# A change to a kernel

A Trainium2 kernel in raw Bass. Each change is traced through the code before it is run; then its result is given, and at the end why.

## The inputs

From the reference program:

~~~python
kernel_name = 'mk_seq_preln_d1_jaxref_r8_be3f04'
_drawn_inputs = setup_inputs
def setup_inputs(seed: int=0):
    np.random.seed(seed)
    _w = jnp.asarray
    def _L0_attn_setup():
        import jax, jax.numpy as jnp
        import numpy as np
        D_INNER, DT_RANK, D_STATE = (256, 64, 16)
        B_SZ, L = (2, 128)
        key = jax.random.key(seed)
        ks = jax.random.split(key, 4)
        x = jax.random.normal(ks[0], (B_SZ, L, D_INNER), dtype=jnp.float32)
        W_xproj = jax.random.normal(ks[1], (DT_RANK + 2 * D_STATE, D_INNER), dtype=jnp.float32) * (1.0 / np.sqrt(D_INNER))
        W_dt = jax.random.normal(ks[2], (D_INNER, DT_RANK), dtype=jnp.float32) * (1.0 / np.sqrt(DT_RANK))
        b_dt = jax.random.normal(ks[3], (D_INNER,), dtype=jnp.float32) * 0.01
        A_log = jnp.log(jnp.broadcast_to(jnp.arange(1, D_STATE + 1, dtype=jnp.float32), (D_INNER, D_STATE)))
        D = jnp.ones((D_INNER,), dtype=jnp.float32)
        return {'x': x, 'W_xproj': W_xproj, 'W_dt': W_dt, 'b_dt': b_dt, 'A_log': A_log, 'D': D}
    _L0_attn_in = _L0_attn_setup()
    def _L0_ffn_setup():
        import jax, jax.numpy as jnp
        import numpy as np
        B, S, D_IN, D_OUT, E = (4, 128, 256, 256, 32)
        MASK_DENSITY = 0.3
        THRESH = 0.5
        key = jax.random.key(seed)
        k_x, k_w, k_m, k_r = jax.random.split(key, 4)
        x = jax.random.normal(k_x, (B, S, D_IN), dtype=jnp.float32)
        bound = np.sqrt(1.0 / D_IN) * np.sqrt(3.0)
        weight = jax.random.uniform(k_w, (D_OUT, D_IN), minval=-bound, maxval=bound, dtype=jnp.float32)
        scale = jnp.ones((D_OUT,), dtype=jnp.float32)
        expert_masks = (jax.random.uniform(k_m, (E, D_OUT, D_IN)) < MASK_DENSITY).astype(jnp.float32)
        router_w = 0.01 * jax.random.normal(k_r, (E, D_IN), dtype=jnp.float32)
        return {'x': x, 'weight': weight, 'scale': scale, 'expert_masks': expert_masks, 'router_w': router_w}
    _L0_ffn_in = _L0_ffn_setup()
    _d = {'L0_attn_x': _L0_attn_in['x'], 'L0_attn_W_xproj': _L0_attn_in['W_xproj'], 'L0_attn_W_dt': _L0_attn_in['W_dt'], 'L0_attn_b_dt': _L0_attn_in['b_dt'], 'L0_attn_A_log': _L0_attn_in['A_log'], 'L0_attn_D': _L0_attn_in['D'], 'L0_ffn_weight': _L0_ffn_in['weight'], 'L0_ffn_scale': _L0_ffn_in['scale'], 'L0_ffn_expert_masks': _L0_ffn_in['expert_masks'], 'L0_ffn_router_w': _L0_ffn_in['router_w']}
    _x0 = _d['L0_attn_x']
    _d['L0_attn_x'] = jax.random.normal(jax.random.fold_in(jax.random.key(seed), 1), (2, 1024, 256), dtype=_x0.dtype)
    del _x0
    return _d
def setup_inputs(seed=0):
    import zlib
    import numpy as np
    out = dict(_drawn_inputs(seed))
    spreads = {'L0_attn_D': (1.0, 0.2), 'L0_ffn_scale': (1.0, 0.2)}
    factors = {'L0_attn_b_dt': 8.0}
    for name, (base, spread) in spreads.items():
        noise = np.random.default_rng([zlib.crc32(name.encode()), seed]).standard_normal(out[name].shape)
        drawn = base * np.exp(spread * noise) if base else spread * noise
        out[name] = jnp.asarray(drawn.astype(out[name].dtype))
    for name, factor in factors.items():
        out[name] = (out[name] * factor).astype(out[name].dtype)
    return out
~~~

## The kernel

This version passes the check below. Parts that the changes do not touch are left out, as marked.

~~~python
import concourse.bass as bass
from concourse import mybir
from contextlib import ExitStack
P = 128
B, L, D = 2, 1024, 256
R, N = 64, 16
E = 32
T = B * L
TB = T // P
LB = L // P
DH = D // P
HC = 512
LH = L // HC
M = 64
TILES = 64
# ... lines 16 to 21 left out
HELD = 6
POOL_STATES = (2, 5, 8, 11, 14)
GROUPS = B * DH
TURNS = GROUPS * N
MASK_FROM = N + 4
SPAN = 2 * D + 2 - D
SKIP = 2 * T
EPS = 1e-5
C_ID, C_TRI, C_ONE, C_RE, C_TILE, C_GO, C_TOK, C_END = 0, 128, 256, 384, 416, 480, 992, 1008
def selective_scan_then_routed_ternary_ffn(nc, x, w_xproj, w_dt, b_dt, a_log, d_skip,
                                           weight, scale, masks, router_w, consts, out):
    fp32, fp16, bf16 = mybir.dt.float32, mybir.dt.float16, mybir.dt.bfloat16
    i32 = mybir.dt.int32
    ALU, ACT, AX = mybir.AluOpType, mybir.ActivationFunctionType, mybir.AxisListType
# ... lines 36 to 38 left out
    with ctx:
        def sb(name, shape, dt=fp32):
            return ctx.enter_context(nc.sbuf_tensor(name, shape, dt))
        def sem(name):
            return ctx.enter_context(nc.semaphore(name))
        cst = sb("cst", [P, C_END])
# ... lines 45 to 47 left out
        tri_bf = sb("tri_bf", [P, P], bf16)
        ones_bf = sb("ones_bf", [P, P], bf16)
        pick = sb("pick", [96, E], bf16)
        x_sb = sb("x_sb", [P, TB, D])
        xn = sb("xn", [P, TB, D])
# ... lines 53 to 71 left out
        wqT = sb("wqT", [P, DH, D], fp16)
# ... lines 73 to 77 left out
        ve = sb("ve", [P, TB])
        lnv = sb("lnv", [P, TB])
        r0 = sb("r0", [P, TB])
        rr = sb("rr", [P, TB])
        rt = sb("rt", [P, TB])
        rstd = sb("rstd", [P, TB])
        shift = sb("shift", [P, TB])
# ... lines 85 to 87 left out
        h = h_and_prod[:, 0:HELD * L].rearrange("p (a l) -> p a l", a=HELD)
        b_apart = h_and_prod[:, HELD * L:(HELD + 2) * L].rearrange("p (a l) -> p a l", a=2)
# ... lines 90 to 93 left out
        wT = sb("wT", [P, E, DH, D], fp16)
        flat = "p a l -> p (a l)"
        before = h_and_prod[:, 4 * L:8 * L]
        wx_nat = before[0:96, 1024:1024 + D]
        wd_nat = before[:, 1536:1536 + DH * R].rearrange("p (h r) -> p h r", h=DH)
        early = wT[:, :, :, :].rearrange("p e h o -> p (e h o)").bitcast(fp32)
        zb = early[:, 0:4 * HC].rearrange("p (q c) -> p q c", q=4)
        soft = early[:, 4 * HC:8 * HC].rearrange("p (q c) -> p q c", q=4)
        bc_rest = early[:, 8 * HC:10 * HC].rearrange("p (c n) -> p c n", c=LH)
        bc_mid = early[:, 10 * HC:11 * HC].bitcast(bf16).rearrange("p (c n) -> p c n", c=LH)
        bc_low = early[:, 11 * HC:12 * HC].bitcast(bf16).rearrange("p (c n) -> p c n", c=LH)
# ... lines 105 to 111 stand in the diff
        xsT_tiles = xsT.rearrange("p j b q (s t) -> p j (b q) s t", t=M)
        y_sb = cb[:, 0:2, :].rearrange("p j (q t d) -> p (j q) t d", t=2, d=D)
        high_low = rows[:, :, 0:D].bitcast(fp16)
        x1 = rows[:, :, SPAN:SPAN + D]
        top_w, token = rows[:, :, SPAN - 2], rows[:, :, SPAN - 1]
        mx = sb("mx", [P, TB])
        se = sb("se", [P, TB])
        spare = route[:, 1, L // 2:L]
        first = sb("first", [P, TB])
        oh = spare[:, 0:TB * E // 2].bitcast(bf16).rearrange("p (t e) -> p t e", t=TB)
        incl, base = (spare[:, TB * E // 2 + n * E:TB * E // 2 + (n + 1) * E] for n in range(2))
        pos = sb("pos", [P, TB], i32)
        te_f = route[0:TILES, 0, L // 2:L // 2 + 1]
        te = sb("te", [1, TILES], i32)
        no_token = sb("no_token", [P, 8])
        to_token = sb("to_token", [P, 8], i32)
        zero = wT[:, E - 4:E, :, :].rearrange("p e h o -> p (e h o)").bitcast(fp32)[:, 0:ROW]
        bank = ctx.enter_context(nc.psum_tensor("bank", [P, 8, HC], fp32))
# ... lines 130 to 135 left out
        mask_ps = w_ps[:, 0:DH * D // 2].bitcast(bf16)
# ... lines 137 to 144 left out
        s_cast = sem("constants_cast")
        s_wq = sem("ternary_ready")
        s_wps = sem("weights_transposed")
        s_wsb = sem("weights_evacuated")
        s_w2 = sem("second_layer_weights_evacuated")
# ... lines 150 to 176 left out
        s_sign = sem("weight_signs_ready")
# ... lines 178 to 184 left out
        s_da = sem("decay_ready")
        s_bx = sem("bx_ready")
# ... lines 187 to 192 left out
        s_wt = sem("mask_evacuated")
        s_wm = sem("expert_weights_ready")
        s_wmp = sem("expert_weights_ready_from_gpsimd")
# ... lines 196 to 198 left out
        s_shift = sem("shift_ready")
        s_xn2 = sem("xn2_ready")
        s_xn2v = sem("xn2_ready_from_vector")
        s_hi = sem("high_parts_ready")
        s_lo = sem("low_parts_ready")
# ... lines 204 to 210 stand in the diff
        s_oh = sem("onehot_ready")
        s_inblk = sem("ranks_in_expert_ready")
        s_rank = sem("ranks_ready")
        s_pos = sem("positions_ready")
# ... lines 215 to 234 left out
        s_topw = sem("softmax_weights_ready")
# ... lines 236 to 238 left out
        lanes = slice(R, 96)
        PROMPT = 2
        LAG = 3
        POOLED = TB - 2
# ... lines 243 to 252 stand in the diff
        where = bank[:, rank_bank, :].rearrange("p (t e) -> p t e", e=E)
        cnt, ntile = (bank[:, logit_bank[1], LB * E + n * E:LB * E + (n + 1) * E].bitcast(i32) for n in range(2))
        pos_f = bank[:, logit_bank[1], LB * E + 2 * E:LB * E + 2 * E + TB]
        pool_turns = [k for k in range(TURNS) if k % N in POOL_STATES]
        of_pool = [sum(1 for p in pool_turns if p < k) for k in range(TURNS + 1)]
        of_dve = [k - of_pool[k] for k in range(TURNS + 1)]
# ... lines 259 to 263 left out
        LOGITS_AT = {2 * N + 8 + t: t for t in range(LB)}
        HALF_LOGITS_AT = {3 * N + 8 + t: t for t in range(LB)}
# ... lines 266 to 274 left out
        def _(sp):
# ... lines 276 to 281 left out
            sp.dma_start(scale_bc[:, :], scale.partition_broadcast(P)).then_inc(s_late, 16)
# ... lines 283 to 285 left out
            def load_c(k):
# ... lines 287 to 291 left out
                sp.dma_start(cb[:, k % RING, :], bc_rows[b, N + n, :].partition_broadcast(P)).then_inc(s_c[k % RING], 16)
# ... lines 293 to 344 left out
        def _(pool):
            pool.memset(zero, 0.0).then_inc(s_zero, 1)
            pool.wait_ge(s_cst, 16)
            pool.tensor_tensor(pick[:, :], ident[0:96, 0:32], ident[0:96, 32:64], ALU.add).then_inc(s_pick, 1)
            pool.wait_ge(s_pick, 1)
            pool.tensor_tensor(pick[:, :], pick[:, :], ident[0:96, 64:96], ALU.add).then_inc(s_pick, 1)
            pool.tensor_copy(ident_bf[:, :], ident).then_inc(s_idbf, 1)
            pool.wait_ge(s_late, 16 * LATE)
            pool.tensor_scalar(w_neg[:, :, :], w_nat[:, :, :], -0.25, None, ALU.is_lt).then_inc(s_sign, 1)
            pool.tensor_scalar(w_pos[:, :, :], w_nat[:, :, :], 0.25, None, ALU.is_gt).then_inc(s_sign, 1)
            pool.wait_ge(s_sign, 2)
            pool.tensor_tensor(w_nat[:, :, :], w_pos[:, :, :], w_neg[:, :, :], ALU.subtract).then_inc(s_wq, 1)
            for dh in range(DH):
                pool.tensor_scalar(diag_d[:, dh, :], ident, dsk[:, dh:dh + 1], None, ALU.mult).then_inc(s_diag, 1)
            pool.wait_ge(s_rstd, 2)
            for t in range(POOLED, TB):
                pool.tensor_scalar(xn[:, t, :], x_sb[:, t, :], mv[:, t, 0:1], rstd[:, t:t + 1],
                                   ALU.subtract, ALU.mult).then_inc(s_xnpool, 1)
            def bx(k):
                i, b, dh = of_pool[k], k // (DH * N), k // N % DH
                pool.wait_ge(s_bload[i % 2], 16 * (i // 2 + 1))
                pool.wait_ge(s_u, 2 if k < N else 4 if k < 2 * N else 8)
                pool.tensor_tensor(b_buffer(k), b_buffer(k), u[:, dh, b * L:(b + 1) * L], ALU.mult).then_inc(s_gbx, 1)
            def product(k):
# ... lines 369 to 372 left out
                pool.tensor_tensor(here, here, cb[:, j, :], ALU.mult).then_inc(s_prod, 1)
            def bc_subtract_high(b, c):
                cols = slice(b * L + c * HC, b * L + (c + 1) * HC)
                pool.wait_ge(s_bchi, LH * b + c + 1)
                pool.tensor_tensor(bc_rest[lanes, c, :], xd[lanes, c * HC:(c + 1) * HC], bc3[lanes, cols],
                                   ALU.subtract).then_inc(s_rest, 1)
                pool.wait_ge(s_rest, LH * b + c + 1)
            def bc_subtract_middle(b, c):
                pool.wait_ge(s_bcmid, LH * b + c + 1)
                pool.tensor_tensor(bc_low[lanes, c, :], bc_rest[lanes, c, :], bc_mid[lanes, c, :], ALU.subtract).then_inc(s_bclow, 1)
                pool.wait_ge(s_bclow, LH * b + c + 1)
            pool.wait_ge(s_xnpool, TB - POOLED)
            for c in range(LH):
                bc_subtract_high(0, c)
            pool.wait_ge(s_bx, 1)
            for c in range(LH):
                bc_subtract_middle(0, c)
            for k in range(TURNS):
                if k + 2 in pool_turns:
                    bx(k + 2)
                if k < TURNS - 1:
                    product(k)
                if k in HIGH_AT or k in MIDDLE_AT:
                    pool.wait_ge(s_prod, k + 1)
                if k in HIGH_AT:
                    bc_subtract_high(1, HIGH_AT[k])
                if k in MIDDLE_AT:
# ... lines 400 to 421 stand in the diff
            for q in range(QUADS):
                f = q % 4
                for blk in range(2):
                    pool.wait_ge(s_fin, q * 2 + (blk + 1))
# ... lines 426 to 430 left out
        def _(act):
            act.dma_start(cst[:, :], consts).then_inc(s_cst, 16)
# ... lines 433 to 438 left out
            def rstd_guess(n, blocks):
                act.wait_ge(s_ve, n)
                act.activation(lnv[:, blocks], ve[:, blocks], ACT.Ln).then_inc(s_lnv, 1)
                act.wait_ge(s_lnv, n)
                act.activation(r0[:, blocks], lnv[:, blocks], ACT.Exp, scale=-0.5).then_inc(s_r0, 1)
            def xnT_out(b, q, src):
                act.wait_ge(s_xnps, DH * LH * b + q + 1)
                dh, c = q % DH, q // DH
                act.activation(xnT[:, dh, b * L + c * HC:b * L + (c + 1) * HC], src, ACT.Copy).then_inc(s_xnsb, 1)
            def low_out(b, c, src):
# ... lines 449 to 453 left out
                act.activation(xd[:, c * HC:(c + 1) * HC], src[0:96, :], ACT.Copy).then_inc(s_low, 1)
            def soft_part(m, src):
# ... lines 456 to 465 left out
                act.activation(soft[:, m % 4, :], soft[:, m % 4, :], ACT.Exp, scale=-1.0).then_inc(s_exp, 1)
                act.wait_ge(s_exp, m + 1)
                act.activation(delta_ps[m], soft[:, m % 4, :], ACT.Ln, bias=1.0).then_inc(s_soft, 1)
            def delta_out(m):
# ... lines 470 to 472 left out
                act.activation(delta[:, dh, cols], delta_ps[m], ACT.Copy).then_inc(s_dsb, 1)
            def bc_high(b, c):
                act.wait_ge(s_low, LH * b + c + 1)
                act.activation(bc3[lanes, b * L + c * HC:b * L + (c + 1) * HC], xd[lanes, c * HC:(c + 1) * HC],
                               ACT.Copy).then_inc(s_bchi, 1)
            def bc_middle(b, c):
                act.wait_ge(s_rest, LH * b + c + 1)
                act.activation(bc_mid[lanes, c, :], bc_rest[lanes, c, :], ACT.Copy).then_inc(s_bcmid, 1)
            def bc_move(b, c, part):
                src = (bc_mid, bc_low)[part]
                act.wait_ge((s_bcmid, s_bclow)[part], LH * b + c + 1)
                act.activation(bc3[32 * part:32 * part + 32, b * L + c * HC:b * L + (c + 1) * HC], src[lanes, c, :],
                               ACT.Copy).then_inc(s_bc3, 1)
            rstd_guess(1, slice(0, LB))
            wd_ps, wx_ps = bank[0:R, 6, 0:D], bank[:, 6, D:D + DH * 96]
            act.wait_ge(s_wps, 1)
            act.activation(wxT[:, :, :], wx_ps.rearrange("p (h k) -> p h k", h=DH), ACT.Copy).then_inc(s_wsb, 1)
            act.activation(wdT[:, :], wd_ps, ACT.Copy).then_inc(s_wsb, 1)
# ... lines 491 to 493 left out
            act.activation(a_exp[:, :, :], alog[:, :, :], ACT.Exp).then_inc(s_amul, 1)
            act.wait_ge(s_amul, 1)
            act.activation(a_neg[:, :, :], a_exp[:, :, :], ACT.Copy, scale=-1.0).then_inc(s_a, 1)
            low_out(0, 0, bank[:, 4, :])
            rstd_guess(2, slice(LB, TB))
# ... lines 499 to 504 left out
                              ).then_inc(s_mask[e % 4], 16)
            def mask_out(e):
                act.wait_ge(s_mps, e + 1)
                if e + 4 < E:
# ... lines 509 to 515 stand in the diff
                    to = b_ps[k % 2]
                    if k >= 2:
                        act.wait_ge(s_scan, k - 1)
                else:
                    to = dA[:, k % RING, :]
                    if k >= RING:
                        act.wait_ge(s_scan, k - 3)
                act.activation(to, delta[:, dh, b * L:(b + 1) * L], ACT.Exp, scale=a_neg[:, dh, n:n + 1]).then_inc(s_da, 1)
            def y_out(g, c=None):
                act.wait_ge(s_sum, N * (g + 1) if c is None else TURNS + c)
                cols = slice(0, L) if c is None else slice(c * HC, (c + 1) * HC)
                act.activation(yT[:, g // DH, g % DH, cols], yacc[:, cols], ACT.Copy).then_inc(s_yT, 1)
            act.wait_ge(s_a, 1)
            for c in range(LH):
                act.wait_ge(s_u, c + 1)
                ins = act.activation(dA[:, 0, c * HC:(c + 1) * HC], delta_ps[c], ACT.Exp, scale=a_neg[:, 0, 0:1])
                if c == 0:
                    xnT_out(1, 1, bank[:, xn_bank[1], :])
            ins.then_inc(s_da, 1)
# ... lines 535 to 546 left out
            for k in range(TURNS):
# ... lines 548 to 570 left out
                if k in (N + 2, N + 3):
                    for part in range(2):
                        bc_move(1, k - N - 2, part)
                if k == ROUTER_AT + 1:
                    act.wait_ge(s_wps, 2)
                    act.activation(rwT[:, :, :], rw_ps.rearrange("p (h e) -> p h e", h=DH), ACT.Copy).then_inc(s_w2, 1)
                    act.activation(rw_part[:, :, :], rw_ps.rearrange("p (h e) -> p h e", h=DH), ACT.Copy,
                                   scale=-1.0 / D).then_inc(s_w2, 1)
                if k == CENTRE_AT + 1:
                    act.wait_ge(s_wps, 3)
                    act.activation(rw_mid[:, :, :], rw_mid_ps.rearrange("p (h e) -> p h e", h=DH), ACT.Copy).then_inc(s_w2, 1)
                if k == SIGNS_AT + 1:
                    act.wait_ge(s_wps, 4)
                    act.activation(wqT[:, :, :], r_ps.rearrange("p (h o) -> p h o", h=DH), ACT.Copy).then_inc(s_w2, 1)
            act.activation(ident16[:, :], ident, ACT.Copy).then_inc(s_cast, 1)
            act.activation(tri_bf[:, :], cst[:, C_TRI:C_TRI + P], ACT.Copy).then_inc(s_cast, 1)
            act.activation(ones_bf[:, :], cst[:, C_ONE:C_ONE + P], ACT.Copy).then_inc(s_cast, 1)
            def x1_out(r):
                act.wait_ge(s_yps, r + 1)
                act.activation(x1[:, 2 * r:2 * r + 2, :], bank[:, x1_bank[r], :].rearrange("p (t d) -> p t d", d=D),
                               ACT.Copy).then_inc(s_x1, 1)
            def apply(t):
                act.activation(xn[:, t, :], x1[:, t, :], ACT.Identity, scale=rstd[:, t:t + 1],
                               bias=shift[:, t:t + 1]).then_inc(s_xn2, 1)
# ... lines 595 to 603 stand in the diff
            for r in range(4):
                x1_out(r)
# ... lines 606 to 618 stand in the diff
            high_part(1)
            for r in range(4, 8):
                x1_out(r)
            rstd_guess(4, slice(LB, TB))
            act.wait_ge(s_shift, 2)
            act.wait_ge(s_logit, 2)
            for t in (8, 9):
                apply(t)
# ... lines 627 to 632 stand in the diff
            act.wait_ge(s_xn2, 12)
            act.wait_ge(s_xn2v, 4)
            high_part(3)
            def quad_out(q, j, head=False):
# ... lines 637 to 639 left out
                act.activation(xsT_tiles[:, j, :, 0::2, :], bank[:, j, :].bitcast(fp16).rearrange("p (a s t) -> p a s t", s=2, t=M),
                               ACT.Copy).then_inc(s_tsb, 1)
            act.wait_ge(s_pad, 1)
            for blk in range(2):
                if blk == 0:
                    act.wait_ge(s_tps0, 1)
                    src, done = first_tps, s_tsb0
                else:
                    act.wait_ge(s_tps, 1)
                    src, done = bank[:, 0, :].bitcast(fp16)[:, 4 * P:8 * P], s_tsb
                act.activation(xsT_tiles[:, 0, 4 * blk:4 * blk + 4, 0::2, :], src.rearrange("p (a s t) -> p a s t", s=2, t=M),
                               ACT.Copy).then_inc(done, 1)
# ... lines 652 to 656 left out
        def _(dve):
            step = [0]
            def then_next(ins):
                step[0] += 1
                ins.then_inc(s_dve, 1)
                dve.wait_ge(s_dve, step[0])
            def norm_stats(blocks, src=x_sb, between=None):
                for t in range(blocks.start, blocks.stop):
                    if x_wait and t % 4 == 0:
                        dve.wait_ge(s_x[t // 4], 16)
                    last = dve.bn_stats(st[:, t, :], src[:, t, :])
# ... lines 668 to 670 left out
                for t in range(blocks.start, blocks.stop):
                    last = dve.bn_aggr(mv[:, t, :], st[:, t, :])
                then_next(last)
                dve.tensor_scalar(ve[:, blocks], mv[:, blocks, 1], EPS, None, ALU.add).then_inc(s_ve, 1)
                if between is not None:
                    between(1)
            def norm_apply(n, blocks, done, src=x_sb, apply=None):
# ... lines 678 to 681 left out
                dve.tensor_tensor(rstd[:, blocks], rr[:, blocks], r0[:, blocks], ALU.mult).then_inc(s_rstd, 1)
                dve.wait_ge(s_rstd, n)
                for t in range(blocks.start, blocks.stop if apply is None else apply):
                    dve.tensor_scalar(xn[:, t, :], src[:, t, :], mv[:, t, 0:1], rstd[:, t:t + 1],
                                      ALU.subtract, ALU.mult).then_inc(done, 1)
# ... lines 687 to 706 left out
            def scan(k):
# ... lines 708 to 711 left out
                else:
# ... lines 713 to 718 left out
                    else:
                        dve.wait_ge(s_bready, of_dve[k] - FED + 1)
                    dve.tensor_tensor(bx, rows_of_b, u[:, dh, b * L:(b + 1) * L], ALU.mult).then_inc(s_bx, 1)
                    dve.wait_ge(s_bx, of_dve[k] + 1)
                dve.wait_ge(s_da, k + 1)
                if k >= HELD:
                    dve.wait_ge(s_sum, k - HELD + 1)
                dve.tensor_tensor_scan(h[:, k % HELD, :], decays, bx, 0.0, ALU.mult, ALU.add).then_inc(s_scan, 1)
            dve.wait_ge(s_u, 2)
            for k in range(TURNS):
                if k % N == 0 and k:
                    dve.wait_ge(s_u, 4 if k == N else 8)
# ... lines 731 to 734 left out
            last = TURNS - 1
            dve.wait_ge(s_crow, 1)
            dve.wait_ge(s_scan, TURNS)
            for c in range(LH):
                cols = slice(c * HC, (c + 1) * HC)
                dve.tensor_tensor(h[:, last % HELD, cols], h[:, last % HELD, cols], b_ps[(last + 1) % 2][:, cols],
                                  ALU.mult).then_inc(s_last, 1)
            def stats(half, first):
                for t in range(half * LB + first * 4, half * LB + first * 4 + 4):
                    if t % 2 == 0:
                        dve.wait_ge(s_x1, t // 2 + 1)
                    last = dve.bn_stats(st[:, t, :], x1[:, t, :])
                if first == 0:
                    return
                then_next(last)
                for t in range(half * LB, half * LB + LB):
                    last = dve.bn_aggr(mv[:, t, :], st[:, t, :])
                then_next(last)
                blocks = slice(half * LB, half * LB + LB)
                dve.tensor_scalar(ve[:, blocks], mv[:, blocks, 1], EPS, None, ALU.add).then_inc(s_ve, 1)
            def rstd_and_shift(half):
                blocks = slice(half * LB, half * LB + LB)
                dve.wait_ge(s_r0, half + 3)
                then_next(dve.tensor_tensor(rr[:, blocks], r0[:, blocks], r0[:, blocks], ALU.mult))
                then_next(dve.tensor_tensor(rt[:, blocks], rr[:, blocks], ve[:, blocks], ALU.mult))
                then_next(dve.tensor_scalar(rr[:, blocks], rt[:, blocks], -0.5, 1.5, ALU.mult, ALU.add))
                dve.tensor_tensor(rstd[:, blocks], rr[:, blocks], r0[:, blocks], ALU.mult).then_inc(s_rstd, 1)
                dve.wait_ge(s_rstd, half + 3)
                dve.scalar_tensor_tensor(shift[:, blocks], mv[:, blocks, 0], -1.0, rstd[:, blocks],
                                         ALU.mult, ALU.mult).then_inc(s_shift, 1)
            from_end = cst[:, C_RE:C_RE + E].unsqueeze(1).to_broadcast([P, LB, E])
            def largest(half):
                t = slice(half * LB, (half + 1) * LB)
                dve.wait_ge(s_logit, half + 1)
                then_next(dve.tensor_reduce(mx[:, t], diff[half], AX.X, ALU.max))
                dve.tensor_tensor(diff[half], diff[half], mx[:, t].unsqueeze(2).to_broadcast([P, LB, E]), ALU.subtract).then_inc(s_diff, 1)
            def one_hot(half):
                t = slice(half * LB, (half + 1) * LB)
                dve.wait_ge(s_diff, half + 1)
# ... lines 774 to 822 stand in the diff
            dve.tensor_reduce(te_f, past, AX.X, ALU.add).then_inc(s_tcol, 1)
            dve.wait_ge(s_trow, 1)
# ... lines 825 to 834 stand in the diff
                dve.wait_ge(s_xs2 if s == 2 and sent is None else s_xs[s // 2], times)
                if sent is not None:
                    dve.wait_ge(s_out[f], sent)
                dve.tensor_scalar(no_token[:, here], rows_of[:, :, SPAN - 1], 0.0, float(SKIP), ALU.is_equal, ALU.mult).then_inc(s_none, 1)
                dve.wait_ge(s_mm, q + 1)
                dve.tensor_tensor(y_sb[:, f, :, :], bank[:, 2 + f, :].rearrange("p (t d) -> p t d", t=2),
                                  scale_bc[:, :].unsqueeze(1).to_broadcast([P, 2, D]), ALU.mult).then_inc(s_ysb, 1)
                dve.wait_ge(s_none, q + 1)
                dve.scalar_tensor_tensor(to_token[:, here], no_token[:, here], -1.0, rows_of[:, :, SPAN - 1],
                                         ALU.add, ALU.add).then_inc(s_to, 1)
                dve.wait_ge(s_ysb, q + 1)
                dve.wait_ge(s_to, q + 1)
                for blk in range(2):
                    dve.scalar_tensor_tensor(y_sb[:, f, blk, :], y_sb[:, f, blk, :], rows_of[:, blk, SPAN - 2:SPAN - 1],
                                             rows_of[:, blk, SPAN:SPAN + D], ALU.mult, ALU.add).then_inc(s_fin, 1)
            def finish_first():
                dve.wait_ge(s_rest0, 16)
                for blk in range(2):
                    one, here = xs_sb[:, 0, blk, :], slice(blk, blk + 1)
                    no = dve.tensor_scalar(no_token[:, here], one[:, SPAN - 1:SPAN], 0.0, float(SKIP), ALU.is_equal, ALU.mult)
                    if blk == 0:
                        then_next(no)
# ... lines 857 to 870 left out
                    dve.scalar_tensor_tensor(y_sb[:, 0, blk, :], y_sb[:, 0, blk, :], one[:, SPAN - 2:SPAN - 1],
                                             one[:, SPAN:SPAN + D], ALU.mult, ALU.add).then_inc(s_fin, 1)
# ... lines 873 to 879 left out
        def _(pe):
# ... lines 881 to 885 left out
            for dh in range(DH):
                mm = pe.transpose(wd_ps[:, dh * P:(dh + 1) * P], wd_nat[:, dh, :], ident)
            mm.then_inc(s_wps, 1)
            def turn_xn(b, q, dst):
                dh, c = q % DH, q // DH
                for t in range(4):
# ... lines 892 to 896 left out
                    mm = pe.transpose(dst[:, t * P:(t + 1) * P], xn[:, blk, dh * P:(dh + 1) * P], ident)
                mm.then_inc(s_xnps, 1)
            def project(b, c, dst):
                cols = slice(b * L + c * HC, b * L + (c + 1) * HC)
                pe.wait_ge(s_xnsb, DH * LH * b + DH * (c + 1))
                for dh in range(DH):
                    mm = pe.matmul(dst[0:96, :], wxT[:, dh, :], xnT[:, dh, cols], start=(dh == 0), stop=(dh == DH - 1))
# ... lines 904 to 930 left out
            def b_rows(k):
# ... lines 932 to 934 left out
                for c in range(LH):
                    cols = slice(b * L + c * HC, b * L + (c + 1) * HC)
                    mm = pe.matmul(b_ps[k % 2][:, c * HC:(c + 1) * HC], pick[:, n:n + 1].to_broadcast([96, P]),
                                   bc3[:, cols], start=True, stop=True)
                mm.then_inc(s_bready, 1)
            def turn_signs(dst):
                for ic in range(DH):
                    for oc in range(DH):
                        mm = pe.transpose(dst[:, ic * D + oc * P:ic * D + (oc + 1) * P],
                                          w_nat[:, oc, ic * P:(ic + 1) * P], ident)
                mm.then_inc(s_wps, 1)
            def turn_mask(e, j, times):
                pe.wait_ge(s_mask[j], times)
                pe.wait_ge(s_wt, e)
                for ic in range(DH):
                    for oc in range(DH):
                        mm = pe.transpose(mask_ps[:, ic * D + oc * P:ic * D + (oc + 1) * P],
                                          mask_upper[:, j, oc, ic * P:(ic + 1) * P], ident_bf[:, :])
                mm.then_inc(s_mps, 1)
            def skip_and_residual(g, t):
# ... lines 955 to 958 left out
                pe.matmul(cols, x_sb[:, b * LB + t, dh * P:(dh + 1) * P], ident,
                          start=False, stop=False, skip_group_check=True)
            def sums(k, j, first=False, last=False, apart=False):
                if k < TURNS - 1:
                    pe.wait_ge(s_prod, k + 1)
                for c in range(LH):
                    if k == TURNS - 1:
                        pe.wait_ge(s_last, c + 1)
                    mm = pe.matmul(yacc[:, c * HC:(c + 1) * HC], ident, h[:, j, c * HC:(c + 1) * HC],
                                   start=first, stop=last, skip_group_check=True)
                    if apart and c == 0:
                        mm.then_inc(s_sum, 1)
                mm.then_inc(s_sum, 1)
# ... lines 972 to 976 left out
            def logits(half, t, dh, first):
                return pe.matmul(bank[:, logit_bank[half], t * E:(t + 1) * E], yT[:, half, dh, t * P:(t + 1) * P],
                                 rw_mid[:, dh, :], start=first, stop=(dh == DH - 1), skip_group_check=True)
            def last_c_row():
                k = TURNS - 1
                pe.wait_ge(s_scan, k)
                for c in range(LH):
                    cols = slice(L + c * HC, L + (c + 1) * HC)
# ... lines 985 to 990 stand in the diff
                    last_c_row()
                if k + 1 == 2 * N:
                    pe.wait_ge(s_bc3, 4 * LH)
                if k + 1 == FED + 1:
                    pe.wait_ge(s_bc3, 2 * LH)
                if FED <= k + 1 < TURNS and k + 1 not in pool_turns:
                    b_rows(k + 1)
                if k >= N and n == LAG:
# ... lines 999 to 1006 stand in the diff
                    pe.wait_ge(s_xnsb, 2 * DH * LH)
                prepare(k)
                if k == ROUTER_AT:
                    pe.wait_ge(s_dsb, B * DH * LH)
                    pe.wait_ge(s_u, B * DH * LH)
                    for dh in range(DH):
                        mm = pe.transpose(rw_ps[:, E * dh:E * dh + E], rw_nat[:, dh * P:(dh + 1) * P], ident[0:E, 0:E])
                    mm.then_inc(s_wps, 1)
                if k == CENTRE_AT:
                    pe.wait_ge(s_w2, 2)
                    for dh in range(DH):
                        here = rw_mid_ps[:, E * dh:E * dh + E]
                        pe.matmul(here, ident, rwT[:, dh, :], start=True, stop=False)
                        pe.matmul(here, cst[:, C_ONE:C_ONE + P], rw_part[:, 0, :], start=False, stop=False)
                        mm = pe.matmul(here, cst[:, C_ONE:C_ONE + P], rw_part[:, 1, :], start=False, stop=True)
                    mm.then_inc(s_wps, 1)
                if k == SIGNS_AT:
                    pe.wait_ge(s_w2, 3)
                    pe.wait_ge(s_wq, 1)
                    turn_signs(r_ps)
                if k in LOGITS_AT:
                    pe.wait_ge(s_w2, 4)
                    for dh in range(DH):
                        mm = logits(0, LOGITS_AT[k], dh, first=(dh == 0))
                    if LOGITS_AT[k] == LB - 1:
                        mm.then_inc(s_logit, 1)
                if k in HALF_LOGITS_AT:
                    pe.wait_ge(s_wt, E)
                    pe.wait_ge(s_yT, GROUPS - 1)
                    logits(1, HALF_LOGITS_AT[k], 0, first=(HALF_LOGITS_AT[k] == 0))
                if 0 <= k - MASK_FROM < E:
                    turn_mask(k - MASK_FROM, k % 4, 16 * ((k - MASK_FROM) // 4 + 1))
            def turn_x1(r):
                for t in range(2):
                    for dh in range(DH):
                        blk = 2 * r + t
# ... lines 1043 to 1075 stand in the diff
            pe.wait_ge(s_te, 1)
            pe.wait_ge(s_scat0, 16 * NEARLY)
            keep_clock(16, bank[:, 5, :])
            def loaded(s, head):
                return (s_xs1 if s == 1 else s_xs2 if s == 2 else s_xs[s // 2]) if head else s_xs[s // 2]
            def turn(q, s, times, head=False, early=False):
# ... lines 1082 to 1087 left out
                for blk in range(2):
                    for part in range(4):
                        at = (4 * blk + part) * P
                        mm = pe.transpose(tps[:, at:at + P], parts[:, blk, part * P:(part + 1) * P], ident16[:, :])
                mm.then_inc(s_tps, 1)
# ... lines 1093 to 1097 left out
            def multiply(q, f, experts, head=False):
# ... lines 1099 to 1101 left out
                for tile in range(4):
                    blk, odd = tile // 2, tile % 2
                    for part in range(4):
                        mm = pe.matmul(bank[:, 2 + f, blk * D:(blk + 1) * D],
                                       xsT[:, f % 2, blk, part, odd * M:odd * M + P],
                                       wT[:, bass.ds(experts[tile], 1), part % 2, :].rearrange("p e o -> p (e o)"),
                                       start=(odd == 0 and part == 0), stop=(odd == 1 and part == 3))
                mm.then_inc(s_mm, 1)
            experts = [experts_of(q) for q in range(2)]
            def turn_first(blk):
# ... lines 1112 to 1114 left out
                for part in range(4):
                    mm = pe.transpose(dst[:, part * P:(part + 1) * P], parts[:, part * P:(part + 1) * P], ident16[:, :])
                mm.then_inc(s_tps0 if blk == 0 else s_tps, 1)
            def multiply_first(blk):
                pe.wait_ge(s_tsb0 if blk == 0 else s_tsb, 1)
                dst = first_y if blk == 0 else bank[:, 2, D:2 * D]
                for odd in range(2):
                    for part in range(4):
                        mm = pe.matmul(dst, xsT[:, 0, blk, part, odd * M:odd * M + P],
# ... lines 1124 to 1133 stand in the diff
            experts[0] = experts_of(2)
            multiply(1, 1, experts[1], head=True)
            experts[1] = experts_of(3)
            turn(2, 2, 16, head=True)
            for s in range(3, 8):
# ... lines 1139 to 1148 left out
def _constants():
# ... lines 1150 to 1155 left out
    c[:, C_TILE:C_TILE + TILES] = np.arange(TILES)
    c[:, C_GO:C_GO + E * TB] = np.arange(E * TB) % TB > 0
    c[:, C_TOK:C_TOK + TB] = 1 + np.arange(P)[:, None] + P * np.arange(TB)
# ... lines 1159 to 1174 left out
~~~

## The check

Each version is built for the chip and then run in the instruction-level simulator with its race detector on. The run must end, and the outputs must be finite and agree with the reference within bounds. A version can fail by a data race, a semaphore race, a deadlock, NaN or inf, wrong values, a read of memory that it has not written, or a refusal by the build. The simulator fills memory that was never written with NaN and refuses most reads of bytes that still belong to an earlier tile. The race detector takes semaphore waits and drains, with what follows from them, as order. Queue order serves between TensorE's matmuls and transposes, except in the row-tile case below; on another engine it does not order a compute instruction's write after an earlier compute instruction's read, whatever the distance. It also counts as data races, when nothing orders them, two engines on one PSUM bank and 32-partition quadrant, reads included; two matmuls from different row tiles of one tiling mode into one bank and quadrant; and two Pool instructions in which different Q7 cores both read or both write the same 16 partitions, the cores being counted from each operand's start partition. A wait on an engine's compute instruction covers its earlier compute instructions. Most reads of SBUF or PSUM bytes last written under another tensor's name are refused, padding included.

## Change 1, to the kernel above

~~~diff
--- before.py
+++ after.py
@@ -105,7 +105,6 @@
         w_neg, w_pos = (early[:, n * HC:(n + 1) * HC].rearrange("p (h i) -> p h i", h=DH) for n in range(12, 14))
         after = dA[:, :, :].rearrange(flat)
         ex = after[:, 0:TB * E].rearrange("p (t e) -> p t e", t=TB)
-        upto = after[:, 2 * TB * E:3 * TB * E]
         past = after[0:TILES, TB * E:TB * E + E]
         xsT = xn[:, :, :].rearrange("p t d -> p (t d)")[:, 0:2 * 2 * 4 * 3 * M // 2].bitcast(fp16).rearrange(
             "p (j b q t) -> p j b q t", j=2, b=2, q=4)
@@ -204,7 +203,9 @@
         s_lov = sem("low_parts_ready_from_vector")
         s_logit = sem("logits_ready")
         s_diff = sem("diff_ready")
-        s_diffs = sem("scaled_diff_ready")
+        s_count = sem("counts_ready")
+        s_sign = sem("signs_in_psum")
+        s_tok = sem("token_numbers_ready")
         s_tcol = sem("tile_experts_in_a_column")
         s_trow = sem("tile_experts_in_a_row")
         s_ex = sem("exp_ready")
@@ -243,10 +244,15 @@
         FED, AHEAD = 2, 3
         Q4 = TB // 4
         NEARLY = TB - 2
-        x1_bank = (2, 3, 4, 5, 5, 2, 3, 0)
+        x1_bank = (2, 3, 4, 5, 2, 3, 0, 1)
         logit_bank = (6, 7)
-        upto_bank, rank_bank, te_bank = 6, 4, 5
-        sign_ps = bank[:, 1, :]
+        rank_bank, te_bank = 4, 5
+        count_ps = bank[:, te_bank, TILES:TILES + E]
+        POOL_EXPERTS = 8
+        def as_words(halves):
+            return halves.bitcast(i32)
+        signs = wqT[:, :, :].rearrange("p h o -> p (h o)")
+        sign_ps = bank[:, 6, 0:DH * D // 2]
         first_tps, first_y = bank[:, 6, 0:D].bitcast(fp16), bank[:, 7, 0:D]
         diff, cand = ([bank[:, logit_bank[half], n * LB * E:(n + 1) * LB * E].rearrange("p (t e) -> p t e", e=E)
                        for half in range(B)] for n in range(2))
@@ -400,22 +406,23 @@
                     bc_subtract_middle(1, MIDDLE_AT[k])
             pool.wait_ge(s_wt, E)
             pool.wait_ge(s_w2, 4)
-            mine = wT[:, E - 8:E, :, :].rearrange("p e h o -> p e (h o)")
-            pool.tensor_tensor(mine, mine, wqT[:, :, :].rearrange("p h o -> p (h o)").unsqueeze(1).to_broadcast([P, 8, DH * D]),
-                               ALU.mult).then_inc(s_wmp, 1)
-            for q in range(Q4 // 2):
-                pool.wait_ge(s_hi, q + 1)
-                pool.tensor_tensor(high_low[:, 4 * q:4 * q + 4, D:2 * D], xn[:, 4 * q:4 * q + 4, :],
-                                   high_low[:, 4 * q:4 * q + 4, 0:D], ALU.subtract).then_inc(s_lo, 1)
-            pool.wait_ge(s_lo, Q4 // 2)
+            mine = wT[:, E - POOL_EXPERTS:E, :, :].rearrange("p e h o -> p e (h o)")
+            pool.tensor_tensor(mine, mine, signs.unsqueeze(1).to_broadcast([P, POOL_EXPERTS, DH * D]), ALU.mult).then_inc(s_wmp, 1)
+            pool.wait_ge(s_bx, of_dve[TURNS])
+            pool.wait_ge(s_da, TURNS)
+            pool.tensor_copy(token, cst[:, C_TOK:C_TOK + TB]).then_inc(s_tok, 1)
+            pool.wait_ge(s_hi, 1)
+            pool.tensor_tensor(high_low[:, 0:4, D:2 * D], xn[:, 0:4, :], high_low[:, 0:4, 0:D], ALU.subtract).then_inc(s_lo, 1)
+            pool.wait_ge(s_tok, 1)
+            pool.wait_ge(s_lo, 1)
             pool.wait_ge(s_zeroed, 16 * BLOCKS)
             for t in range(TB):
                 if t == 0 or t == PROMPT:
                     pool.wait_ge(s_pos, 1 if t == 0 else 2)
                 if t % LB == 0:
                     pool.wait_ge(s_topw, t // LB + 1)
-                if t >= LB and t % 4 == 0:
-                    pool.wait_ge(s_lov, t // 4 - Q4 // 2 + 1)
+                if t and t % 4 == 0:
+                    pool.wait_ge(s_lov, t // 4)
                 pool.indirect_dma_start(xs, bass.IndirectOffsetOnAxis(ap=pos[:, t:t + 1], axis=0),
                                         rows[:, t, :], None).then_inc(s_scat0 if t < NEARLY else s_scat, 16)
             pool.memset(xsT_tiles[:, :, :, 1, :].rearrange("p j a t -> p (j a) t"), 0.0).then_inc(s_pad, 1)
@@ -509,7 +516,8 @@
                     load_mask(e + 4)
                 if e == E - 4:
                     act.wait_ge(s_zeroed, 16 * BLOCKS)
-                act.activation(wT[:, e, :, :].rearrange("p h o -> p (h o)"), mask_ps, ACT.Copy).then_inc(s_wt, 1)
+                act.activation(wT[:, e, :, :].rearrange("p h o -> p (h o)"), mask_ps, ACT.Copy,
+                               scale=-1.0 if e < E - POOL_EXPERTS else 1.0).then_inc(s_wt, 1)
             def decay(k):
                 b, dh, n = k // (DH * N), k // N % DH, k % N
                 if k in pool_turns:
@@ -595,9 +603,13 @@
             def high_part(q):
                 act.activation(high_low[:, 4 * q:4 * q + 4, 0:D], xn[:, 4 * q:4 * q + 4, :], ACT.Copy).then_inc(s_hi, 1)
             def exp_of(half):
-                t = slice(half * LB, (half + 1) * LB)
-                act.wait_ge(s_diffs, half + 1)
-                act.activation(ex[:, t, :], ex[:, t, :], ACT.Exp).then_inc(s_ex, 1)
+                act.wait_ge(s_oh, half + 1)
+                act.wait_ge(s_shift, half + 1)
+                for t in range(LB):
+                    at = half * LB + t
+                    ins = act.activation(ex[:, at, :], diff[half][:, t, :], ACT.Exp, scale=rstd[:, at:at + 1],
+                                         accum_out=se[:, at:at + 1])
+                ins.then_inc(s_ex, 1)
             act.wait_ge(s_bx, of_dve[TURNS])
             if pool_turns:
                 act.wait_ge(s_gbx, len(pool_turns))
@@ -606,13 +618,13 @@
             for c in range(LH):
                 y_out(GROUPS - 1, c)
             rstd_guess(3, slice(0, LB))
-            exp_of(0)
             act.wait_ge(s_shift, 1)
             act.wait_ge(s_logit, 1)
             for t in range(4):
                 apply(t)
             act.wait_ge(s_xn2, 4)
             high_part(0)
+            exp_of(0)
             for t in range(4, 8):
                 apply(t)
             act.wait_ge(s_xn2, 8)
@@ -627,6 +639,7 @@
             act.wait_ge(s_xn2, 10)
             act.wait_ge(s_xn2v, 2)
             high_part(2)
+            act.wait_ge(s_pos, 2)
             exp_of(1)
             for t in (14, 15):
                 apply(t)
@@ -774,49 +787,44 @@
                 then_next(dve.scalar_tensor_tensor(cand[half], diff[half], 0.0, from_end, ALU.is_equal, ALU.mult))
                 then_next(dve.tensor_reduce(first[:, t], cand[half], AX.X, ALU.max))
                 dve.tensor_tensor(oh[:, t, :], cand[half], first[:, t].unsqueeze(2).to_broadcast([P, LB, E]), ALU.is_equal).then_inc(s_oh, 1)
-            def scaled(half):
-                t = slice(half * LB, (half + 1) * LB)
-                dve.tensor_tensor(ex[:, t, :], diff[half], rstd[:, t].unsqueeze(2).to_broadcast([P, LB, E]),
-                                  ALU.mult).then_inc(s_diffs, 1)
             def weights(half):
                 t = slice(half * LB, (half + 1) * LB)
                 dve.wait_ge(s_ex, half + 1)
-                then_next(dve.tensor_reduce(se[:, t], ex[:, t, :], AX.X, ALU.add))
-                dve.reciprocal(top_w[:, t], se[:, t])
-                dve.tensor_copy(token[:, t], cst[:, C_TOK + half * LB:C_TOK + (half + 1) * LB]).then_inc(s_topw, 1)
+                dve.reciprocal(top_w[:, t], se[:, t]).then_inc(s_topw, 1)
             largest(0)
             one_hot(0)
             stats(0, 0)
             stats(0, 1)
             rstd_and_shift(0)
-            scaled(0)
             largest(1)
             one_hot(1)
-            weights(0)
-            dve.wait_ge(s_rank, 1)
-            then_next(dve.tensor_tensor_scan(upto, cst[:, C_GO:C_GO + E * TB], bank[:, upto_bank, :], 0.0, ALU.mult, ALU.add))
-            then_next(dve.tensor_scalar(cnt, upto[:, TB - 1::TB], float(M - 1), None, ALU.add))
+            dve.wait_ge(s_count, 1)
+            then_next(dve.tensor_scalar(cnt, count_ps, float(M - 1), None, ALU.add))
             then_next(dve.tensor_scalar(ntile, cnt, M.bit_length() - 1, None, ALU.arith_shift_right))
             then_next(dve.tensor_tensor_scan(incl, cst[:, C_ONE:C_ONE + E], ntile, 0.0, ALU.mult, ALU.add))
             then_next(dve.tensor_tensor(base, incl, ntile, ALU.subtract))
+            def low_part(q):
+                dve.wait_ge(s_hi, q + 1)
+                dve.tensor_tensor(high_low[:, 4 * q:4 * q + 4, D:2 * D], xn[:, 4 * q:4 * q + 4, :],
+                                  high_low[:, 4 * q:4 * q + 4, 0:D], ALU.subtract).then_inc(s_lov, 1)
+            dve.wait_ge(s_rank, 1)
             for t in (slice(0, PROMPT), slice(PROMPT, TB)):
-                then_next(dve.tensor_tensor(where[:, t, :], where[:, t, :], upto.rearrange("p (e t) -> p t e", e=E)[:, t, :], ALU.add))
                 then_next(dve.scalar_tensor_tensor(where[:, t, :], base.unsqueeze(1).to_broadcast([P, t.stop - t.start, E]),
                                                    float(M), where[:, t, :], ALU.mult, ALU.add))
                 then_next(dve.tensor_tensor(where[:, t, :], where[:, t, :], oh[:, t, :], ALU.mult))
                 then_next(dve.tensor_reduce(pos_f[:, t], where[:, t, :], AX.X, ALU.add))
                 dve.tensor_copy(pos[:, t], pos_f[:, t]).then_inc(s_pos, 1)
+                if t.start == 0:
+                    weights(0)
+            low_part(1)
             stats(1, 0)
             stats(1, 1)
             rstd_and_shift(1)
             for t in range(LB + 2, LB + 6):
                 dve.tensor_scalar(xn[:, t, :], x1[:, t, :], mv[:, t, 0:1], rstd[:, t:t + 1],
                                   ALU.subtract, ALU.mult).then_inc(s_xn2v, 1)
-            scaled(1)
             for q in range(Q4 // 2, Q4):
-                dve.wait_ge(s_hi, q + 1)
-                dve.tensor_tensor(high_low[:, 4 * q:4 * q + 4, D:2 * D], xn[:, 4 * q:4 * q + 4, :],
-                                  high_low[:, 4 * q:4 * q + 4, 0:D], ALU.subtract).then_inc(s_lov, 1)
+                low_part(q)
                 if q == Q4 // 2:
                     weights(1)
             then_next(dve.tensor_scalar(past, incl[0:TILES, :], cst[0:TILES, C_TOK:C_TOK + 1], None, ALU.is_lt))
@@ -825,10 +833,12 @@
             dve.tensor_scalar(te[:, :], bank[0:1, te_bank, 0:TILES], float(E - 1), None, ALU.min).then_inc(s_te, 1)
             dve.wait_ge(s_wt, E)
             dve.wait_ge(s_w2, 4)
-            dve.wait_ge(s_wps, 5)
-            for e in range(0, E - 8, 8):
-                eight = wT[:, e:e + 8, :, :].rearrange("p e h o -> p e (h o)")
-                dve.tensor_tensor(eight, eight, sign_ps.unsqueeze(1).to_broadcast([P, 8, DH * D]), ALU.mult).then_inc(s_wm, 1)
+            dve.tensor_tensor(as_words(sign_ps), as_words(signs), as_words(signs), ALU.bitwise_and).then_inc(s_sign, 1)
+            dve.wait_ge(s_sign, 1)
+            for e in range(0, E - POOL_EXPERTS, 8):
+                eight = as_words(wT[:, e:e + 8, :, :].rearrange("p e h o -> p e (h o)"))
+                dve.tensor_tensor(eight, eight, as_words(sign_ps).unsqueeze(1).to_broadcast([P, 8, DH * D // 2]),
+                                  ALU.bitwise_and).then_inc(s_wm, 1)
             def finish(q, s, times, sent=None):
                 f, rows_of = s % 4, xs_sb[:, s // 2, 2 * (s % 2):2 * (s % 2) + 2, :]
                 here = slice(2 * f, 2 * f + 2)
@@ -985,6 +995,9 @@
                     mm = pe.matmul(b_ps[(k + 1) % 2][:, c * HC:(c + 1) * HC], pick[:, N + k % N:N + k % N + 1].to_broadcast([96, P]),
                                    bc3[:, cols], start=True, stop=True)
                 mm.then_inc(s_crow, 1)
+            def SUMS_AT(k):
+                done = max(0, k - LAG if k <= TURNS - 3 else k - LAG + 1)
+                return range(done, max(0, k + 1 - LAG if k < TURNS - 3 else k + 2 - LAG))
             for k in range(TURNS):
                 g, n = k // N, k % N
                 if k == TURNS - 1:
@@ -999,8 +1012,8 @@
                     pe.wait_ge(s_yT, g)
                 if k == LAG:
                     pe.wait_ge(s_dsb, 2)
-                if k >= LAG:
-                    sums(k - LAG, (k - LAG) % HELD, first=(n == LAG), last=(n == LAG - 1))
+                for j in SUMS_AT(k):
+                    sums(j, j % HELD, first=(j % N == 0), last=(j % N == N - 1))
                 if RING <= n < RING + LB:
                     skip_and_residual(g, n - RING)
                 if k == 1:
@@ -1043,33 +1056,44 @@
                         mm = pe.transpose(bank[:, x1_bank[r], t * D + dh * P:t * D + (dh + 1) * P],
                                           yT[:, blk // LB, dh, (blk % LB) * P:(blk % LB + 1) * P], ident)
                 mm.then_inc(s_yps, 1)
-            sums(TURNS - 3, (TURNS - 3) % HELD)
             pe.wait_ge(s_scan, TURNS)
             turn_x1(0)
             turn_x1(1)
+            sums(TURNS - 2, (TURNS - 2) % HELD)
             pe.wait_ge(s_last, LH)
             turn_x1(2)
             turn_x1(3)
-            sums(TURNS - 2, (TURNS - 2) % HELD)
             sums(TURNS - 1, (TURNS - 1) % HELD, last=True, apart=True)
             for c in range(LH):
                 pe.wait_ge(s_yT, GROUPS + c)
                 for t in range(4 * c, 4 * c + 4):
                     mm = logits(1, t, 1, first=False)
             mm.then_inc(s_logit, 1)
+            def ranks(half):
+                blocks = range(half * LB, (half + 1) * LB)
+                pe.wait_ge(s_oh, half + 1)
+                for t in blocks:
+                    mm = pe.matmul(count_ps, ones_bf[:, :], oh[:, t, :], start=(t == 0), stop=(t == TB - 1),
+                                   skip_group_check=True)
+                if half:
+                    mm.then_inc(s_count, 1)
+                pe.matmul(bank[:, rank_bank, half * LB * E:(half + 1) * LB * E], tri_bf[:, :],
+                          oh[:, blocks.start:blocks.stop, :].rearrange("p t e -> p (t e)"), start=(half == 0), stop=False,
+                          skip_group_check=True)
+                for t in blocks:
+                    mm = pe.matmul(bank[:, rank_bank, t * E:TB * E], ones_bf[:, :], oh[:, t:t + 1, :].to_broadcast([P, TB - t, E]),
+                                   start=False, stop=(t == TB - 1), skip_group_check=True)
+                if half:
+                    mm.then_inc(s_rank, 1)
             pe.wait_ge(s_x1, 4)
+            pe.wait_ge(s_cast, 3)
+            ranks(0)
             for r in range(4, 8):
                 turn_x1(r)
+            ranks(1)
             def keep_clock(n, dst):
                 for _ in range(n):
                     pe.matmul(dst, ident16[:, :], wqT[:, :, :].rearrange("p h o -> p (h o)"), start=True, stop=True)
-            pe.wait_ge(s_oh, 2)
-            pe.wait_ge(s_cast, 3)
-            oh_f = oh[:, :, :].rearrange("p t e -> p (t e)")
-            pe.matmul(bank[:, upto_bank, :].rearrange("p (e t) -> p e t", e=E), ones_bf[:, :], oh[:, :, :].rearrange("p t e -> p e t"),
-                      start=True, stop=True)
-            pe.matmul(bank[:, rank_bank, :], tri_bf[:, :], oh_f, start=True, stop=True).then_inc(s_rank, 1)
-            turn_signs(sign_ps)
             pe.wait_ge(s_x1, 8)
             pe.wait_ge(s_tcol, 1)
             pe.matmul(bank[0:1, te_bank, 0:TILES], te_f, ident[0:TILES, 0:TILES], start=True, stop=True).then_inc(s_trow, 1)
@@ -1124,10 +1148,10 @@
                                        wT[:, bass.ds(experts[0][2 * blk + odd], 1), part % 2, :].rearrange("p e o -> p (e o)"),
                                        start=(odd == 0 and part == 0), stop=(odd == 1 and part == 3))
                 mm.then_inc(s_mm0 if blk == 0 else s_mm, 1)
+            pe.wait_ge(s_wm, (E - POOL_EXPERTS) // 8)
+            pe.wait_ge(s_wmp, 1)
             for blk in range(2):
                 turn_first(blk)
-            pe.wait_ge(s_wm, E // 8 - 1)
-            pe.wait_ge(s_wmp, 1)
             multiply_first(0)
             turn(1, 1, 16, head=True, early=True)
             multiply_first(1)
~~~

### Trace

1. The diff, in order.
 - `upto` is removed from the `dA` alias.
 - `s_diffs` goes. `s_count`, `s_sign = sem("signs_in_psum")` and `s_tok` come.
 - `x1_bank` becomes (2,3,4,5,2,3,0,1). `count_ps` is in bank 5, columns 64 to 95. `sign_ps` moves from bank 1 to bank 6, columns 0 to 255.
 - Pool: `mine` keeps the multiply; the token copy moves here; it makes low part 0 only, and its `s_lov` waits change.
 - `mask_out`: scale -1.0 for e < 24.
 - `exp_of` reads `diff` in PSUM with `accum_out=se`, in a new place.
 - DVE: `scaled` and the `upto` scan go, `low_part` is added, and the expert weights use `bitwise_and` after a copy of the signs.
 - PE: `SUMS_AT`, `ranks`, no second `turn_signs`, and the waits on `s_wm`/`s_wmp` move ahead of `turn_first`.

2. `SUMS_AT`: is any state summed twice or dropped? TURNS = 4*16 = 64 and LAG = 3. k=0: done=0, range(0,0), empty. k=3: range(0,1). k=30: range(27,28). k=61: done=58, stop 60, so 58 and 59. k=62: done=60, stop 61, so 60. k=63: done=61, stop 62, so 61. Afterwards come `sums(62)` and `sums(63)`. Each state appears once and in order. `first=(j % N == 0)` agrees with the old `n == LAG`.

3. `x1_bank` and `ranks(0)`: does a matmul hit bank 4 or 5 while ScalarE still reads x1 there? `pe.wait_ge(s_x1, 4)` stands before `ranks(0)`, and r=2,3 in banks 4 and 5 are evacuated by the first four `x1_out`. r=4,5 reuse 2,3 after the same wait. Closed for those banks. Banks 0 and 1 carry earlier users whose definitions are left out; `s_last`, `s_yT` and `s_x1` are passed before r=6,7.

4. Accumulation in banks 4 and 5. `count_ps` has start at t=0 and adds through t=15, alone in bank 5. In bank 4 the first triangular matmul (half 0) starts and writes columns 0 to 255. Then the ones matmuls for t=0 write columns 0 to 511: bits set below 256 add, clear bits above overwrite, as the Trainium skill's PSUM page says. Half 1 has no start and adds everywhere. Block t's own count is included, as the removed inclusive scan included it. DVE waits on `s_count` before reading bank 5 and on `s_rank` before bank 4. That agrees.

5. Queue deadlock? ScalarE runs `high_part(0)`, then `exp_of(0)` waiting on `s_oh` 1 and `s_shift` 1, both signalled before DVE's `weights(0)`. DVE `low_part(1)` needs `s_hi` 2, which `high_part(1)` gives without needing anything later of DVE. `exp_of(1)` waits on `s_pos` 2, given before `stats(1, 0)`. Pool at t=4, 8, 12 wants `s_lov` 1, 2, 3, from q=1, 2, 3. No cycle appears.

6. PSUM reads by `exp_of`. Half 0 reads bank 6; DVE finished `one_hot(0)` there and next uses bank 7. `sign_ps` is written into bank 6 only after `weights(0)` waited on `s_ex`. Half 1 reads bank 7 after `s_pos` 2, after which DVE leaves `cnt`, `ntile` and `pos_f` alone. `first_tps` in bank 6 is written after `s_wm` 3, so after DVE's last read of `sign_ps`. These close.

7. Values of the AND. A mask entry 1 times -1.0 is fp16 0xBC00; 0 becomes 0x8000. A sign of +1 is 0x3C00, -1 is 0xBC00, 0 is 0. 0xBC00 AND 0x3C00 = 0x3C00 (+1), 0xBC00 AND 0xBC00 = -1, and 0x8000 gives a signed zero. The widths match: 512 fp16 are 256 words, and `sign_ps` is 256 fp32 columns. The write to PSUM is of 4-byte elements, and the second instruction has one PSUM input. Legal, and right if the signs are there.

8. Who guards the signs? DVE issues:
 `dve.tensor_tensor(as_words(sign_ps), as_words(signs), as_words(signs), ALU.bitwise_and).then_inc(s_sign, 1)`
 `dve.wait_ge(s_sign, 1)`
 and then reads `sign_ps` in the loop for e = 0, 8, 16. Is `s_sign` at 0 when this begins? The list of semaphores already has `s_sign = sem("weight_signs_ready")`, and the added `s_sign = sem("signs_in_psum")` stands further down in the same function. The later assignment rebinds the name, and all the engine functions below use the second semaphore.

9. Its increments, by hand. Pool early: `w_neg ... .then_inc(s_sign, 1)` makes 1, `w_pos ... .then_inc(s_sign, 1)` makes 2, then `pool.wait_ge(s_sign, 2)` and `s_wq` 1. PE waits on `s_wq` 1 before `turn_signs(r_ps)`; ScalarE then copies `wqT`, making `s_w2` 4. DVE passes `dve.wait_ge(s_w2, 4)` before its copy, so `s_sign` is already 2 on every schedule. The copy will make it 3. `wait_ge(s_sign, 1)` is therefore met before the copy has finished, and orders nothing about it.

10. Does anything else order the copy before the first AND? The lines between are only that wait; no drain or other semaphore stands there. The Trainium skill's VectorE page states that the DRAIN between ops does not make a same-engine read after write safe: the tail of a just-written tile was read stale. So the write of 256 words of bank 6 and the reads by the AND for e=0 have nothing the detector accepts as order.

11. Could the fault count as a semaphore race instead? Pool's wait at 2 precedes the DVE increment through the chain `s_wq`, `s_wps`, `s_w2`, so the third increment cannot meet it. Pool's two increments precede DVE's wait through the same chain. The semaphore's values are all ordered; what is missing is only the order of the data.

12. Weighing. Sums, ranks, the bank moves and the bit arithmetic hold. The rebound `s_sign` leaves DVE's wait vacuous on every schedule, and the read of `sign_ps` after its write unordered. Forecast: a data race on `sign_ps` in bank 6. A report as a semaphore race is the lesser possibility.

Verdict before the run: it fails with a data race (chance of passing: 5 in 100).

### Result

The version failed with a data race.

~~~text
RaceCondition: Single-core race (core 0)
READ(bank) without proper synchronization with prior op WRITE(bank) which is DVE instruction #263, but this READ is only synchronized with DVE instructions through #261.
Prior Instruction I-1887 : DVE TensorTensor wait:S[second_layer_weights_evacuated]>=4 out=[dt.int32@bank_set+3072:[[4096, 128], [1, 256]]] in=[dt.int32@wqT_set:[[256, 128], [1, 256]], dt.int32@wqT_set:[[256, 128], [1, 256]]] op=AluOpType.bitwise_and  update:S[signs_in_psum]++1
Current Instruction I-1889 : DVE TensorTensor wait:S[signs_in_psum]>=1 out=[dt.int32@wT_set:[[8192, 128], [1, 2048]]] in=[dt.int32@wT_set:[[8192, 128], [1, 2048]], dt.int32@bank_set+3072:[[4096, 128], [0, 8], [1, 256]]] op=AluOpType.bitwise_and  update:S[expert_weights_ready]++1
~~~

## Trying a fix

Steps 8 to 10 found it. The message's I-1887 is the copy into `sign_ps` (DVE #263), I-1889 the first AND, synchronized only through #261. Its `signs_in_psum` wait at 1 counts Pool's earlier increments, so the two semaphores need separate names.

~~~diff
--- before.py
+++ after.py
@@ -205,5 +205,5 @@
         s_diff = sem("diff_ready")
         s_count = sem("counts_ready")
-        s_sign = sem("signs_in_psum")
+        s_sign_ps = sem("signs_in_psum")
         s_tok = sem("token_numbers_ready")
         s_tcol = sem("tile_experts_in_a_column")
@@ -834,6 +834,6 @@
             dve.wait_ge(s_wt, E)
             dve.wait_ge(s_w2, 4)
-            dve.tensor_tensor(as_words(sign_ps), as_words(signs), as_words(signs), ALU.bitwise_and).then_inc(s_sign, 1)
-            dve.wait_ge(s_sign, 1)
+            dve.tensor_tensor(as_words(sign_ps), as_words(signs), as_words(signs), ALU.bitwise_and).then_inc(s_sign_ps, 1)
+            dve.wait_ge(s_sign_ps, 1)
             for e in range(0, E - POOL_EXPERTS, 8):
                 eight = as_words(wT[:, e:e + 8, :, :].rearrange("p e h o -> p e (h o)"))
~~~

With the names apart, Pool's two increments return to `weight_signs_ready`, and only the copy raises `signs_in_psum`, so DVE's wait at 1 covers the write before every AND. Both semaphores were already allocated, so their count is unchanged. A second fault may have been hidden: likely places are Pool's early `token` write into `rows`, whose definition is left out, and the PSUM banks reused by `x1_bank`. Their printed waits look sufficient, so a pass is expected. Chance of passing: 86 in 100.

The patched version passed the check.

The run confirms that naming the second semaphore apart closes the reported race, and that no second fault shows in this check; the patched version was not run on a chip. The patch cures the fault and takes back no part of the change. By steps 9 and 11 a wait at 3 on the shared semaphore would count the copy as well; that was not run.

## Why change 1 failed

The rule that decides the case is that, for the check, a read after a write on DVE needs a wait or a drain that covers the write; it comes from the check's description and the message, and the Trainium skill's VectorE page supports it. The earlier kernel filled `sign_ps` from TensorE and guarded it with `dve.wait_ge(s_wps, 5)`. That page measured a stale tail of about 32 bf16 columns; here each word is first read about 256 words after its write, so whether a chip would read stale words is not settled, and no version was run on one.

The trace in hindsight. Steps 8 to 10 decided it, and the report as a data race settles step 11's doubt. Recounts hold: 64 turns, sums 0 to 63 once each, `s_w2` 2+1+1 = 4, `s_wm` 24/8 = 3, 256 words per sign row. Step 3 leaned on left-out definitions for the earlier users of banks 0 and 1; the patched version keeps that place unchanged and passes the check. Step 7's 0x8000 for a zero mask entry rests on the sign of ScalarE's zero result, which no printed line shows; an AND with 0x0000 gives a zero too, so the step's conclusion stands.

To carry over. When a change adds a semaphore to a long function, search for its Python name among the existing ones, and count every increment that reaches the object before trusting the count of a wait on it.
